# A change to a kernel

A Trainium2 kernel in raw Bass. Each change is traced through the code before it is run; then its result is given, and at the end why.

## The inputs

The reference program's inputs, by name, type and shape:

~~~text
x: float32 [32, 64, 256]
cond_256: float32 [32, 64]
mask_SxS_bk1: bool [64, 64]
L0_cond_Wq: float32 [256, 256]
L0_cond_Wk: float32 [256, 256]
L0_cond_Wv: float32 [256, 256]
L0_cond_Wo: float32 [256, 256]
L0_cond_rms_scale: float32 [256]
L0_cond_Wc: float32 [512, 64]
L0_cond_bc: float32 [512]
L0_ffn_router_w: float32 [8, 256]
L0_ffn_w1: float32 [8, 1024, 256]
L0_ffn_b1: float32 [8, 1024]
L0_ffn_w2: float32 [8, 256, 1024]
L0_ffn_b2: float32 [8, 256]
L1_cond_rms_w: float32 [256]
L1_cond_wg_W: float32 [256, 8]
L1_cond_wg_b: float32 [8]
L1_cond_gg_W: float32 [64, 8]
L1_cond_gg_b: float32 [8]
L1_cond_W1: float32 [8, 256, 512]
L1_cond_b1: float32 [8, 512]
L1_cond_W2: float32 [8, 512, 512]
L1_cond_b2: float32 [8, 512]
L1_cond_W3: float32 [8, 512, 256]
L1_cond_b3: float32 [8, 256]
L1_ffn_norm_w: float32 [256]
L1_ffn_wq: float32 [256, 2048]
L1_ffn_keys: float32 [8, 64, 2, 128]
L1_ffn_expert_down: float32 [4096, 256]
L1_ffn_expert_up: float32 [4096, 256]
~~~

## The kernel

This version passes the check below. Parts that the changes do not touch are left out, as marked.

~~~python
from contextlib import ExitStack
import numpy as np
import concourse.bass as bass
from concourse import mybir
F32 = mybir.dt.float32
BF16 = mybir.dt.bfloat16
U32 = mybir.dt.uint32
I32 = mybir.dt.int32
U8 = mybir.dt.uint8
ALU = mybir.AluOpType
ACT = mybir.ActivationFunctionType
AX = mybir.AxisListType
P = 128
BATCH, SEQ, D = 32, 64, 256
TOK = BATCH * SEQ
NT = TOK // P
KD = D // P
HEADS, DH = 16, 16
COND = 64
NE, TOPK = 8, 2
F0 = 1024
M1 = 512
GT = TOPK * NT + NE - 1
PH, PKEYS, PDK = 8, 64, 128
PE_N = PKEYS * PKEYS
BIG = 1e30
ROUND = 1.5 * 2 ** 23
REG = 4096
NA = 4
NG = TOK // 512
NC, G2, SUB = PE_N // P, 2 * P, 16
GROUPS = TOK // G2
SPLIT = 4
PART = PE_N // SPLIT
BLOCKS = [(0, 1, 16), (1, 1, 8), (2, 2, 5), (4, 4, 3), (8, 8, 1)]
FIRST = [0] * 17
for _a0, _na, _nb in BLOCKS:
    for _a in range(_a0, _a0 + _na):
        FIRST[_a + 1] = FIRST[_a] + _nb
NCAND = FIRST[16]
class Own:
    def __init__(self, sem):
        self.sem, self.n = sem, 0
    def up(self):
        self.n += 1
        return self.sem, 1
class Space:
    pass
def bcast(a, names, shape, /, **sizes):
    return a.rearrange(names, **sizes).to_broadcast(shape)
def memory(nc, root):
    m = Space()
    def sb(name, shape, dt=F32):
        return root.enter_context(nc.sbuf_tensor(name, shape, dt))
    m.banks = root.enter_context(nc.psum_tensor("banks", [P, 8, 512], F32))
# ... lines 56 to 62 left out
    m.iotag = sb("iotag", [P, GT, NE])
# ... lines 64 to 81 left out
    m.rows_in = nc.dram_tensor("rows_in", [TOK, D], F32, kind="Internal").ap()
    m.rows_out = nc.dram_tensor("rows_out", [GT * P, D], F32, kind="Internal").ap()
# ... lines 84 to 102 left out
    m.before = sb("before", [P, NT, NE])
# ... lines 104 to 116 left out
    m.xg = [sb(f"xg{n}", [P, D]) for n in range(3)]
# ... lines 118 to 120 left out
    def carver(at):
        def carve(*shape):
            nonlocal at
            n = int(np.prod(shape))
            piece, at = m.weights[:, at:at + n], at + n
            if len(shape) == 1:
                return piece
            names = " ".join(f"d{j}" for j in range(len(shape)))
            return piece.rearrange(f"p ({names}) -> p {names}", **{f"d{j}": shape[j] for j in range(len(shape))})
        return carve
    carve = carver((NE - NA) * REG)
# ... lines 132 to 151 left out
    m.rows_hot = [m.hs[k][:, :].bitcast(BF16).rearrange("p (i j) -> p i j", j=P) for k in range(TOPK)]
    m.tiles_hot = [m.ht[k][:, 0:3 * NT * GT // 2].bitcast(BF16).rearrange("p (m i j) -> p m i j", m=3, j=GT) for k in range(TOPK)]
    m.first0 = [m.weights[:, x * REG:x * REG + 2048].rearrange("p (c f) -> p c f", c=KD) for x in range(NE - 3, NE)]
    m.first1 = [m.weights[:, x * REG:x * REG + 3072] for x in range(NE - 4, NE)]
    m.mixb = [m.hs[n // 4][:, (n % 4) * D:(n % 4 + 1) * D] for n in range(8)]
    carve = carver(0)
    m.hid = carve(NC, G2)
    m.hidf = m.hid.rearrange("p c t -> p (c t)")
    m.wqp = m.hidf[:, 0:4096].rearrange("p (g n) -> p g n", g=2 * PH)
    m.keyp = m.hidf[:, 4096:5120].rearrange("p (g n) -> p g n", g=2 * PH)
    m.mixb2 = [m.hidf[:, 5120 + n * D:5120 + (n + 1) * D] for n in range(8)]
    m.downT = carve(KD, PE_N)
    m.up = carve(NC, D)
    m.wkey = carve(KD, 2 * PH * PKEYS)
    m.xnT = carve(KD, TOK)
    m.placed = carve(P * SUB // 2).bitcast(BF16).rearrange("p (t a) -> p t a", t=SUB)
    m.iota_hi = m.iotag[:, :, :].rearrange("p j e -> p (j e)")[:, 0:NC * SUB // 2].bitcast(BF16).rearrange("p (a t) -> p a t", t=SUB)
    m.iota_lo = m.iotap[:, 0:P // 2].bitcast(BF16)
    attf = m.att[:, :, :].rearrange("p n d -> p (n d)")
    m.lo, m.hi, m.hw = [], [], []
    for n in range(2):
        o = n * 2048
        m.lo.append(attf[:, o:o + 1024].bitcast(BF16).rearrange("p (t a) -> p t a", t=SUB))
        m.hi.append(attf[:, o + 1024:o + 1280].bitcast(BF16).rearrange("p (a t) -> p a t", t=SUB))
        m.hw.append(attf[:, o + 1280:o + 2048].bitcast(BF16).rearrange("p (m a t) -> p m a t", m=3, t=SUB))
    m.sims, m.rest = [m.ht[0][:, :], m.tokens4[:, :]], m.ht[1][:, :]
    s0, s1 = m.hs[0][:, :], m.hs[1][:, :]
    m.top = s0[:, 0:256]
    m.topi = s0[:, 256:512].bitcast(U32)
    m.w16 = s0[:, 512:640]
    m.j16 = s0[:, 640:768].bitcast(U32)
    m.packs = s1[:, 0:384]
    m.di = s1[:, 384:512].bitcast(BF16).rearrange("p (s m h) -> p s m h", s=2, m=16)
    m.key_f = s1[:, 512:768]
    m.i1h = s1[:, 768:832].bitcast(BF16)
    m.i2h = s1[:, 832:896].bitcast(BF16)
    m.q_h = s1[:, 896:960].bitcast(BF16)
    m.cand = m.ybias_f[:, 0:432].rearrange("p (h j) -> p h j", h=PH)
    m.cand2 = m.ybias_f[:, 432:864].rearrange("p (h j) -> p h j", h=PH)
    lk = m.ybias_f[:, 864:2048].bitcast(BF16)
    edges = [m.thr[:, :, :].rearrange("p e m -> p (e m)").bitcast(BF16), m.xg[1][:, P * 3 // 2:D].bitcast(BF16)]
    m.ta, m.tm, m.td = (a.rearrange("p (m h) -> p m h", h=PH) for a in (edges[0][:, 0:P], edges[0][:, P:2 * P], edges[1]))
    m.cmp = carve(16 * P // 2).bitcast(BF16).rearrange("p (m n) -> p m n", m=16)
    m.prod = lk[:, 0:2048].rearrange("p (m n) -> p m n", m=16)
    m.prod2 = m.rest.bitcast(BF16).rearrange("p (m n) -> p m n", m=16)
    m.jh = lk[:, 2048:2176]
    m.bh = lk[:, 2176:2304]
    m.turn = [m.xg[0][:, n * P:(n + 1) * P].bitcast(BF16).rearrange("p (a n) -> p a n", a=2) for n in range(2)]
    m.wpart = [m.xg[1 + n][:, 0:P * 3 // 2].bitcast(BF16).rearrange("p (a n) -> p a n", a=3) for n in range(2)]
    m.wres = s0[:, 768:1024].rearrange("p (a n) -> p a n", a=2)
    m.sum8 = m.ybias_f[:, 0:512].bitcast(BF16).rearrange("p (m n) -> p m n", m=8)
    return m
SEMAPHORES = """
dve_own act_own pool_own
consts hmask_ready vbd_zero iotax_ready
ld_wq ld_wkvo ld_xt0 ld_xt1 ld_mask ld_x ld_small ld_w0 ld_w1 ld_rows ld_bias ld_keys ld_down ld_up
qk_proj qk_copied kbd_made v_proj v_copied scored masked nmx_ready exps_done rsum_read probs_ready
turned_p pts_copied weighed ots_copied out_proj att_kept squared
ssq_scaled sqrt_done ones_set cond_wide mod_done att_modulated att_turned xnt_copied logits_done
score_ready summed counted placed rows_ready inverse_summed slots_ready tiles_ready inverse_ready gate_diff gate_exp gate_ready
ld_first0 ld_first1 ld_first2 ld_second0 ld_second1 ld_second2 ld_second3
ld_xg0 ld_xg1 ld_xg2 st_ys0 st_ys1
x_turned xgt_copied h_done bcol_ready h_gelu y_done ys_ready
ld_mix0 ld_mix1 ld_mix2 ld_mix3 ld_mix4 ld_mix5 ld_mix6 ld_mix7 mixed
# ... lines 216 to 221 left out
def semaphores(nc, root):
    return {n: root.enter_context(nc.semaphore(n)) for n in SEMAPHORES}
def constants_pool(e, m, s, own):
# ... lines 225 to 237 left out
    e.iota(m.iotag[:, :, :], [[1, GT], [0, NE]], base=0, channel_multiplier=0,
           allow_small_or_imprecise_dtypes=True).then_inc(s["consts"], 1)
    e.memset(m.hmask[:, :, :], 1.0).then_inc(*own.up())
    e.wait_ge(own.sem, own.n)
    e.affine_select(out=m.hmask[:, :, 0], in_=m.hmask[:, :, 0], compare_op=ALU.is_ge, fill=0.0,
                    base=0, pattern=[[-DH, 8]], channel_multiplier=1).then_inc(*own.up())
    e.wait_ge(own.sem, own.n)
    e.affine_select(out=m.hmask[:, :, 0], in_=m.hmask[:, :, 0], compare_op=ALU.is_ge, fill=0.0,
                    base=DH - 1, pattern=[[DH, 8]], channel_multiplier=-1).then_inc(s["hmask_ready"], 1)
    for vs in m.vbd:
        for v in vs:
            e.memset(v, 0.0).then_inc(s["vbd_zero"], 1)
def load_last0(e, m, s, io, x):
    e.dma_start(m.weights[:, x * REG + 2048:(x + 1) * REG].rearrange("p (c f) -> p c f", c=F0 // P),
                io["w2T"][x].rearrange("(c p) f -> p c f", p=P)).then_inc(s["ld_w0"], 16)
def load_last1(e, m, s, io, x):
    e.dma_start(m.weights[:, x * REG + 3072:(x + 1) * REG].rearrange("p (c f) -> p c f", c=M1 // P),
                io["W3"][x].rearrange("(c p) f -> p c f", p=P)).then_inc(s["ld_w1"], 16)
# ... lines 256 to 280 left out
B_S, B_T, B_O, B_W = 0, 2, 5, 6
PROJ = (4, 7)
def attention_sp(e, m, s, io):
    for g in range(2, NG):
        e.wait_ge(s["v_proj"], 2 * (4 * (g - 2) + 3) + 2)
        e.dma_start(m.xt[g % 2][:, :, :], io["xT"][:, g * 512:(g + 1) * 512].rearrange("(c p) t -> p c t", p=P)
                    ).then_inc(s[f"ld_xt{g % 2}"], 16)
def attention_pe(e, m, s):
    banks, ident = m.banks, m.ident
    taken, turn = [None, None], 0
    def projection_bank(sem, value):
        nonlocal turn
        turn += 1
        before, taken[turn % 2] = taken[turn % 2], (s[sem], value)
        if before:
            e.wait_ge(*before)
        return PROJ[turn % 2]
    def queries_keys(g, part):
        w, c = (m.wq, m.wk)[part // KD], part % KD
        b = projection_bank("qk_copied", 4 * g + part + 1)
        if part == 0:
            if g == 0:
                e.wait_ge(s["ld_wq"], 16)
            e.wait_ge(s[f"ld_xt{g % 2}"], 16 * (g // 2 + 1))
        if g == 0 and part == KD:
            e.wait_ge(s["ld_wkvo"], 48)
        for k in range(KD):
            i = e.matmul(banks[:, b, :], w[:, k, c * P:(c + 1) * P], m.xt[g % 2][:, k, :], start=(k == 0), stop=(k == KD - 1))
        i.then_inc(s["qk_proj"], 1)
    def values(i):
        xg, tl = m.xt[(i // 4) % 2], (i % 4) * P
        for bb in range(2):
            t0 = tl + bb * SEQ
            vb = projection_bank("v_copied", 2 * i + bb + 1)
            for par in range(2):
                for k in range(KD):
                    q = e.matmul(banks[par * SEQ:(par + 1) * SEQ, vb, 0:P], xg[:, k, t0:t0 + SEQ],
                                 m.wv[:, k, par * P:(par + 1) * P], start=(k == 0), stop=(k == KD - 1))
            q.then_inc(s["v_proj"], 1)
    def scores(i):
        g, tl = i // 4, (i % 4) * P
        e.wait_ge(s["kbd_made"], i + 1)
        if i > 0:
            e.wait_ge(s["masked"], i)
        for bb in range(2):
            for c in range(KD):
                q = e.matmul(banks[bb * SEQ:(bb + 1) * SEQ, B_S + c, :], m.qt[g % 2][:, c, tl + bb * SEQ:tl + (bb + 1) * SEQ],
                             m.kbd[bb][:, c, :, :].rearrange("p h t -> p (h t)"), start=True, stop=True)
        q.then_inc(s["scored"], 1)
    def turned_probabilities(i):
        e.wait_ge(s["probs_ready"], i + 1)
        if i > 0:
            e.wait_ge(s["pts_copied"], i)
        for hp in range(8):
            q = e.transpose(banks[:, B_T + hp // 4, (hp % 4) * P:(hp % 4 + 1) * P],
                            m.prb[i % 2][:, 2 * hp:2 * hp + 2, :].rearrange("p h t -> p (h t)"), ident[:, :])
        q.then_inc(s["turned_p"], 1)
    def weigh_values(i):
        e.wait_ge(s["pts_copied"], i + 1)
        e.wait_ge(s["v_copied"], 2 * i + 2)
        if i > 0:
            e.wait_ge(s["ots_copied"], i)
        for bb in range(2):
            for hp in range(8):
                r, c = 32 * (hp % 4), (hp // 4) * P
                q = e.matmul(banks[r:r + 32, B_O, c + bb * SEQ:c + (bb + 1) * SEQ], m.vbd[i % 3][bb][:, hp, :],
                             m.pts[:, hp, bb * SEQ:(bb + 1) * SEQ], start=True, stop=True, tile_position=(0, r))
        q.then_inc(s["weighed"], 1)
    def output(i):
        e.wait_ge(s["ots_copied"], i + 1)
        if i > 0:
            e.wait_ge(s["att_kept"], i)
        for c in range(KD):
            q = e.matmul(banks[:, B_W, 0:D], m.ots[:, c, :], m.wo[:, c, :], start=(c == 0), stop=(c == KD - 1))
        q.then_inc(s["out_proj"], 1)
    for part in range(4):
# ... lines 357 to 360 left out
    for part in range(3):
# ... lines 362 to 376 left out
def attention_dve(e, m, s, own):
    banks = m.banks
    e.wait_ge(s["ld_mask"], 32)
    e.tensor_scalar(m.mneg[:, 0, :], m.mask8, -BIG, None, ALU.mult)
    e.tensor_scalar(m.scm[0][:, 0, :], m.mask8, -1.0, 1.0, ALU.mult, ALU.add).then_inc(*own.up())
    e.wait_ge(own.sem, own.n)
    e.tensor_reduce(m.valid[:, 0:1], m.scm[0][:, 0, :], AX.X, ALU.max).then_inc(*own.up())
    e.wait_ge(own.sem, own.n)
    e.reciprocal(m.valid[:, 1:2], m.valid[:, 0:1]).then_inc(*own.up())
    e.wait_ge(own.sem, own.n)
    e.tensor_tensor(m.valid[:, 2:3], m.valid[:, 0:1], m.valid[:, 1:2], ALU.mult).then_inc(*own.up())
    e.wait_ge(own.sem, own.n)
    e.wait_ge(s["hmask_ready"], 1)
    def keys(i):
        g, tl = i // 4, (i % 4) * P
        e.wait_ge(s["qk_copied"], 4 * g + 4)
        if i > 0:
            e.wait_ge(s["scored"], i)
        for bb in range(2):
            t0 = tl + bb * SEQ
            for c in range(KD):
                q = e.tensor_tensor(m.kbd[bb][:, c, :, :], m.kt[g % 2][:, c:c + 1, t0:t0 + SEQ].to_broadcast([P, 8, SEQ]),
                                    m.hmask[:, :, :].to_broadcast([P, 8, SEQ]), ALU.mult)
        q.then_inc(s["kbd_made"], 1)
# ... lines 401 to 414 left out
    value_turn, turn = {}, 4
# ... lines 416 to 427 left out
    def exponents(i):
        n = i % 2
        e.wait_ge(s["scored"], i + 1)
        if i > 1:
            e.wait_ge(s["exps_done"], i - 1)
        e.tensor_tensor(m.scm[n], banks[:, B_S:B_S + 2, :].rearrange("p a (h t) -> p (a h) t", h=8),
                        m.mneg[:, :, :].to_broadcast([P, HEADS, SEQ]), ALU.add).then_inc(s["masked"], 1)
        e.wait_ge(s["masked"], i + 1)
        e.tensor_reduce(m.mx[:, n, :], m.scm[n], AX.X, ALU.max).then_inc(*own.up())
        e.wait_ge(own.sem, own.n)
        e.tensor_scalar(m.nmx[:, n, :], m.mx[:, n, :], -(DH ** -0.5), None, ALU.mult).then_inc(s["nmx_ready"], 1)
    def take_weighed(i):
        e.wait_ge(s["weighed"], i + 1)
        if i > 0:
            e.wait_ge(s["out_proj"], i)
        e.tensor_copy(m.ots.rearrange("p c t -> p (c t)"), banks[:, B_O, 0:2 * P]).then_inc(s["ots_copied"], 1)
    def normalise(i):
        n = i % 2
        e.wait_ge(s["exps_done"], i + 1)
        e.reciprocal(m.rinv[:, n, :], m.rsum[:, n, :]).then_inc(s["rsum_read"], 1)
        e.wait_ge(s["rsum_read"], i + 1)
        e.tensor_scalar(m.rinv[:, n, :], m.rinv[:, n, :], m.valid[:, 2:3], None, ALU.mult).then_inc(*own.up())
        e.wait_ge(own.sem, own.n)
        e.tensor_tensor(m.prb[n], m.prb[n], bcast(m.rinv[:, n, :], "p (h o) -> p h o", [P, HEADS, SEQ], o=1),
                        ALU.mult).then_inc(s["probs_ready"], 1)
    def keep_output(i):
        e.wait_ge(s["out_proj"], i + 1)
        e.tensor_copy(m.att[:, i, :], banks[:, B_W, 0:D]).then_inc(s["att_kept"], 1)
# ... lines 456 to 473 left out
def attention_act(e, m, s, own):
    banks = m.banks
    turn = 0
    def take_projection(g, part):
        dst, c = (m.qt, m.kt)[part // KD], part % KD
        e.wait_ge(s["qk_proj"], 4 * g + part + 1)
        if g >= 2 and part == 0:
            e.wait_ge(s["scored"], 4 * (g - 2) + 4)
        e.copy(dst[g % 2][:, c, :], banks[:, PROJ[turn % 2], :]).then_inc(s["qk_copied"], 1)
    def exponentials(i):
        n = i % 2
        e.wait_ge(s["nmx_ready"], i + 1)
        if i > 1:
            e.wait_ge(s["turned_p"], i - 1)
            e.wait_ge(s["rsum_read"], i - 1)
        for h in range(HEADS):
            q = e.activation(m.prb[n][:, h, :], m.scm[n][:, h, :], ACT.Exp, bias=m.nmx[:, n, h:h + 1],
                             scale=DH ** -0.5, accum_out=m.rsum[:, n, h:h + 1])
        q.then_inc(s["exps_done"], 1)
    def take_turned(i):
        e.wait_ge(s["turned_p"], i + 1)
        if i > 0:
            e.wait_ge(s["weighed"], i)
        e.copy(m.pts[:, 0:4, :].rearrange("p h t -> p (h t)"), banks[:, B_T, :])
        e.copy(m.pts[:, 4:8, :].rearrange("p h t -> p (h t)"), banks[:, B_T + 1, :]).then_inc(s["pts_copied"], 1)
    def square(i):
        e.wait_ge(s["att_kept"], i + 1)
        if i > 0:
            e.wait_ge(s["squared"], i)
        e.activation(m.sqj, m.att[:, i, :], ACT.Square, accum_out=m.ssq[:, i:i + 1]).then_inc(s["squared"], 1)
    for part in range(4):
# ... lines 505 to 508 left out
    for part in range(3):
# ... lines 510 to 523 left out
def scale_sums_dve(e, s, dst, src, eps, own):
    e.tensor_scalar(dst, src, 1.0 / D, eps, ALU.mult, ALU.add).then_inc(s["ssq_scaled"], 1)
def root_act(e, s, dst, n):
    e.wait_ge(s["ssq_scaled"], n)
    e.activation(dst, dst, ACT.Sqrt).then_inc(s["sqrt_done"], 1)
def invert_dve(e, s, dst, n, own):
    e.wait_ge(s["sqrt_done"], n)
    e.reciprocal(dst, dst).then_inc(*own.up())
    e.wait_ge(own.sem, own.n)
def modulation_pe(e, m, s, smalls):
    banks = m.banks
    def modulate(i):
        n = i % 2
        e.wait_ge(s["cond_wide"], i + 1)
        if i == 0:
            e.wait_ge(s["ld_small"], smalls)
        if i > 1:
            e.wait_ge(s["att_modulated"], i - 1)
        e.matmul(banks[:, n, :], m.condx[0:COND + 1, n, :], m.modw[:, :], start=True, stop=True).then_inc(s["mod_done"], 1)
    def logits(i):
        e.wait_ge(s["xnt_copied"], i + 1)
        for c in range(KD):
            q = e.matmul(banks[:, 4, i * NE:(i + 1) * NE], m.xnt[:, i % 2, c, :], m.rw[:, c, :], start=(c == 0), stop=(c == KD - 1))
        q.then_inc(s["logits_done"], 1)
# ... lines 548 to 564 left out
def modulation_dve(e, m, s, own):
    banks = m.banks
# ... lines 567 to 573 left out
    for i in range(NT):
        n = i % 2
        e.wait_ge(s["mod_done"], i + 1)
        e.scalar_tensor_tensor(m.gmod[:, n, :], banks[:, n, D:2 * D], 1.0, m.rsbc[:, :], ALU.add, ALU.mult).then_inc(*own.up())
        e.wait_ge(own.sem, own.n)
        e.scalar_tensor_tensor(m.att[:, i, :], m.att[:, i, :], m.rms[:, i:i + 1], m.gmod[:, n, :],
                               ALU.mult, ALU.mult).then_inc(*own.up())
        e.wait_ge(own.sem, own.n)
        e.tensor_tensor(m.att[:, i, :], m.att[:, i, :], banks[:, n, 0:D], ALU.add).then_inc(s["att_modulated"], 1)
    e.wait_ge(s["logits_done"], NT)
    e.tensor_copy(m.logit[:, :, :].rearrange("p a b -> p (a b)"), banks[:, 4, 0:NT * NE]).then_inc(s["score_ready"], 1)
def modulation_act(e, m, s, own):
    def widen(i):
        n = i % 2
        if i > 1:
            e.wait_ge(s["mod_done"], i - 1)
        e.copy(m.condx[0:COND + 1, n, :].rearrange("p (b s) -> p b s", b=2),
               bcast(m.silu1[:, 2 * i:2 * i + 2], "p (b s) -> p b s", [COND + 1, 2, SEQ], s=1)).then_inc(s["cond_wide"], 1)
    root_act(e, s, m.rms[:, :], 1)
    e.wait_ge(s["ld_small"], 15 * 16)
# ... lines 594 to 598 left out
    for i in range(NT):
# ... lines 600 to 603 left out
        if i > 1:
            e.wait_ge(s["logits_done"], i - 1)
        e.copy(m.xnt[:, n, :, :].rearrange("p c t -> p (c t)"), m.banks[:, 2 + n, 0:2 * P]).then_inc(s["xnt_copied"], 1)
def store_rows_sp(e, m, s, src, ready, n0):
    for i in range(0, NT, 4):
        e.wait_ge(s[ready], n0 + i + 4)
        e.dma_start(m.rows_in[i * P:(i + 4) * P, :].rearrange("(n p) d -> p n d", p=P), src[:, i:i + 4, :]).then_inc(s["ld_rows"], 16)
def route_dve(e, m, s, r, own):
    banks, score = m.banks, m.logit
# ... lines 613 to 629 left out
    for w, dst in zip((1, 2, 4, 8), (m.before[:, :, :], m.sums[:, :, :]) * 2):
# ... lines 631 to 633 left out
        src = dst
    e.tensor_tensor(m.before[:, :, :], m.sums[:, :, :], m.both[:, :, :], ALU.subtract).then_inc(s["summed"], 1)
    e.wait_ge(s["counted"], r + 1)
    e.tensor_tensor(m.thr[:, :, :], bcast(banks[:, 5, 0:NE], "p (a o) -> p a o", [P, NE, 16], o=1), m.iota16[:, :, :],
# ... lines 638 to 642 left out
    for w, dst in zip((1, 2, 4), (m.upto_e[:, :], m.base_e[:, :], m.upto_e[:, :])):
# ... lines 644 to 646 left out
        src = dst
    e.tensor_tensor(m.base_e[:, :], m.upto_e[:, :], m.ntile[:, :], ALU.subtract).then_inc(*own.up())
    based = own.n
    e.tensor_tensor(m.te[:, :, :], m.iotag[:, :, :], bcast(m.upto_e[:, :], "p (o a) -> p o a", [P, GT, NE], o=1),
# ... lines 651 to 656 left out
    placed = own.n
# ... lines 658 to 691 left out
def route_pe(e, m, s, r):
    banks = m.banks
# ... lines 694 to 696 left out
    e.matmul(banks[:, 4, 0:NT * NE], m.ones[:, :], m.before[:, :, :].rearrange("p a b -> p (a b)"), start=False, stop=True
             ).then_inc(s["placed"], 1)
    for k in range(TOPK):
        e.wait_ge(s["rows_ready"], TOPK * r + k + 1)
# ... lines 701 to 705 left out
def expert_of(e, m, j):
    return e.value_load(m.tile_e[0:1, j:j + 1], min_val=0, max_val=NE - 1)
def fetch_pool(e, m, s, j, taken, r):
    n = j % 3
    if j >= 3:
        e.wait_ge(s[taken], j - 2)
    e.indirect_dma_start(m.xg[n][:, :], None, m.rows_in[:, :], bass.IndirectOffsetOnAxis(ap=m.inverse[:, j:j + 1], axis=0)
                         ).then_inc(s[f"ld_xg{n}"], 16)
XG_LOADS = [len(range(n, GT, 3)) for n in range(3)]
YS_STORES = [len(range(n, GT, 2)) for n in range(2)]
B_X, B_H, B_Y = 0, 1, 5
def experts0_pool(e, m, s):
    e.wait_ge(s["ld_rows"], 16 * 4)
    e.wait_ge(s["inverse_ready"], 1)
    for j in range(GT):
        fetch_pool(e, m, s, j, "x_turned", 0)
def experts0_pe(e, m, s):
    banks = m.banks
    def inputs(j):
        e.wait_ge(s[f"ld_xg{j % 3}"], 16 * (j // 3 + 1))
        if j > 0:
            e.wait_ge(s["xgt_copied"], j)
        for c in range(KD):
            q = e.transpose(banks[:, B_X, c * P:(c + 1) * P], m.xg[j % 3][:, c * P:(c + 1) * P], m.ident[:, :])
        q.then_inc(s["x_turned"], 1)
    def outputs(j):
        x = expert_of(e, m, j)
        by = B_Y + j % 2
        e.wait_ge(s["h_gelu"], j + 1)
        if j > 1:
            e.wait_ge(s["ys_ready"], j - 1)
        for c in range(F0 // P):
            q = e.matmul(banks[:, by, 0:D], m.ht[j % 2][:, c * P:(c + 1) * P], m.weights[:, bass.ds(x * REG + 2048 + c * D, D)],
                         start=(c == 0), stop=(c == F0 // P - 1))
        q.then_inc(s["y_done"], 1)
# ... lines 741 to 763 left out
    banks = m.banks
    def inputs(j):
        e.wait_ge(s["x_turned"], j + 1)
        if j > 1:
            e.wait_ge(s["h_done"], 2 * (j - 1))
        e.tensor_copy(m.xnt[:, j % 2, :, :].rearrange("p c t -> p (c t)"), banks[:, B_X, 0:D]).then_inc(s["xgt_copied"], 1)
    def outputs(j):
        x = expert_of(e, m, j)
        e.wait_ge(s["y_done"], j + 1)
        if j > 1:
            e.wait_ge(s[f"st_ys{j % 2}"], 16 * (j // 2))
        e.tensor_tensor(m.ys[j % 2][:, :], banks[:, B_Y + j % 2, 0:D], m.ybias_f[:, bass.ds(x * D, D)], ALU.add).then_inc(s["ys_ready"], 1)
# ... lines 776 to 788 left out
    banks = m.banks
# ... lines 790 to 800 left out
def store_ys_sp(e, m, s, j, ready):
    e.wait_ge(s[ready], j + 1)
    e.dma_start(m.rows_out[j * P:(j + 1) * P, :], m.ys[j % 2][:, :]).then_inc(s[f"st_ys{j % 2}"], 16)
def load_first0(e, m, s, io, j):
    x = expert_of(e, m, j)
    e.dma_start(m.first0[j % 3], io["w1T"][bass.ds(x, 1), :, :].rearrange("o (c p) f -> p (o c) f", p=P)
                ).then_inc(s[f"ld_first{j % 3}"], 16)
def experts0_sp(e, m, s, io):
    e.wait_ge(s["tiles_ready"], 1)
    for j in range(3):
        load_first0(e, m, s, io, j)
    for j in range(1, GT + 1):
        if j + 2 < GT:
            e.wait_ge(s["h_done"], 2 * j)
            load_first0(e, m, s, io, j + 2)
        store_ys_sp(e, m, s, j - 1, "ys_ready")
        if j % NT == 0:
            e.wait_ge(s["y_done"], j)
            load_last1(e, m, s, io, j // NT - 1)
def mix_pool(e, m, s, bufs, r):
    for n in range(2):
        e.wait_ge(s[f"st_ys{n}"], 16 * YS_STORES[n] * (r + 1))
    for i in range(NT):
        for k in range(TOPK):
            n = (i * TOPK + k) % 8
            if i >= 4:
                e.wait_ge(s["mixed"], NT * r + i - 3)
            e.indirect_dma_start(bufs[n], None, m.rows_out[:, :], bass.IndirectOffsetOnAxis(ap=m.slots[:, k, i:i + 1], axis=0)
                                 ).then_inc(s[f"ld_mix{n}"], 16)
def mix_landed(e, s, i, k, r):
    n = (i * TOPK + k) % 8
    e.wait_ge(s[f"ld_mix{n}"], 16 * (4 * r + i // 4 + 1))
def gates0_dve(e, m, s, own):
    e.tensor_tensor(m.slot_f[:, 0, :], m.top8[:, :, 1], m.top8[:, :, 0], ALU.subtract).then_inc(s["gate_diff"], 1)
    e.wait_ge(s["gate_exp"], 1)
    e.tensor_scalar(m.slot_f[:, 0, :], m.slot_f[:, 1, :], 1.0, None, ALU.add).then_inc(*own.up())
    e.wait_ge(own.sem, own.n)
    e.reciprocal(m.gate[:, :, 0], m.slot_f[:, 0, :]).then_inc(*own.up())
    e.wait_ge(own.sem, own.n)
    e.tensor_tensor(m.gate[:, :, 1], m.gate[:, :, 0], m.slot_f[:, 1, :], ALU.mult).then_inc(*own.up())
def gates0_act(e, m, s):
    e.wait_ge(s["gate_diff"], 1)
    e.activation(m.slot_f[:, 1, :], m.slot_f[:, 0, :], ACT.Exp).then_inc(s["gate_exp"], 1)
# ... lines 844 to 857 left out
def mix0_sp(e, m, s, io):
    e.wait_ge(s["y_done"], GT)
    for x in range(GT // NT, NE):
        load_last1(e, m, s, io, x)
    store_rows_sp(e, m, s, m.x_sb, "mixed", 0)
    e.wait_ge(s["ys_ready"], GT)
    e.dma_start(m.ybias[:, :, :], bcast(io["m3"], "(a e) d -> a e d", [P, NE, D], a=1)).then_inc(s["ld_bias"], 16)
def gating_pe(e, m, s):
    banks = m.banks
    def logits(i):
        e.wait_ge(s["xnt_copied"], NT + i + 1)
        if i == 0:
            e.wait_ge(s["wgr_ready"], 1)
        for c in range(KD):
            q = e.matmul(banks[:, 4, i * NE:(i + 1) * NE], m.xnt[:, i % 2, c, :], m.wgr[:, c, :], start=(c == 0), stop=(c == KD - 1))
        q.then_inc(s["logits_done"], 1)
    e.wait_ge(s["ys_ready"], GT)
    e.wait_ge(s["h_gelu"], GT)
    for i in range(NT):
        n = i % 2
        e.wait_ge(s["cond_gate"], i + 1)
        e.matmul(banks[:, 5, i * NE:(i + 1) * NE], m.condx[:, n, :], m.gg1[:, :], start=True, stop=True).then_inc(s["gate_soft"], 1)
        e.wait_ge(s["mixed"], i + 1)
        if i > 1:
# ... lines 882 to 888 left out
def gating_act(e, m, s):
    for n in range(2):
        e.wait_ge(s[f"st_ys{n}"], 16 * YS_STORES[n])
    for i in range(NT):
# ... lines 893 to 899 left out
        e.copy(m.condx[:, n, :].rearrange("p (b s) -> p b s", b=2),
               bcast(m.cond1[:, 2 * i:2 * i + 2], "p (b s) -> p b s", [COND + 2, 2, SEQ], s=1)).then_inc(s["cond_gate"], 1)
        e.wait_ge(s["x1_turned"], i + 1)
        if i > 1:
            e.wait_ge(s["logits_done"], NT + i - 1)
        e.copy(m.xnt[:, n, :, :].rearrange("p c t -> p (c t)"), m.banks[:, 2 + n, 0:2 * P]).then_inc(s["xnt_copied"], 1)
    root_act(e, s, m.rms[:, :], 2)
    e.wait_ge(s["smx_ready"], 1)
    e.activation(m.logit[:, :, :], m.logit[:, :, :], ACT.Exp).then_inc(s["gate_exp"], 1)
def gating_dve(e, m, s, own):
    banks, score = m.banks, m.logit
# ... lines 911 to 915 left out
    e.wait_ge(s["logits_done"], 2 * NT)
    e.tensor_tensor(score[:, :, :], by8(4), rows8(m.rms[:, :]), ALU.mult).then_inc(*own.up())
    e.wait_ge(own.sem, own.n)
    e.wait_ge(s["gate_soft"], NT)
# ... lines 920 to 922 left out
    e.wait_ge(own.sem, own.n)
    e.tensor_tensor(score[:, :, :], score[:, :, :], rows8(m.smx[:, :]), ALU.subtract).then_inc(s["smx_ready"], 1)
    e.wait_ge(s["gate_exp"], 2)
    e.tensor_reduce(m.smx[:, :], score[:, :, :], AX.X, ALU.add).then_inc(*own.up())
    e.wait_ge(own.sem, own.n)
    e.reciprocal(m.smx[:, :], m.smx[:, :]).then_inc(*own.up())
    e.wait_ge(own.sem, own.n)
    e.tensor_tensor(score[:, :, :], score[:, :, :], rows8(m.smx[:, :]), ALU.mult).then_inc(s["score_ready"], 1)
A_X, A_H1, A_H2, A_Y = 0, 1, 3, 5
FIRST1 = 4
FIRST1_LOADS = [len(range(n, GT, FIRST1)) for n in range(FIRST1)]
def experts1_pool(e, m, s):
    e.wait_ge(s["ld_rows"], 2 * 16 * 4)
    e.wait_ge(s["inverse_ready"], 2)
    for j in range(GT):
        fetch_pool(e, m, s, j, "xb_turned", 1)
def experts1_pe(e, m, s):
    banks = m.banks
    x = {}
    def inputs(j):
        n = j % 3
        e.wait_ge(s[f"ld_xg{n}"], 16 * (XG_LOADS[n] + j // 3 + 1))
        if j > 0:
            e.wait_ge(s["xbt_copied"], j)
        for c in range(KD):
            q = e.transpose(banks[:, A_X, c * P:(c + 1) * P], m.xg[n][:, c * P:(c + 1) * P], m.ident[:, :])
        q.then_inc(s["xb_turned"], 1)
    def hidden(j, bank, src, chunks, offset, done):
        w = m.first1[j % FIRST1][:, offset:offset + chunks * M1].rearrange("p (k f) -> p k f", k=chunks)
        for c in range(M1 // P):
            for k in range(chunks):
                q = e.matmul(banks[:, bank, c * P:(c + 1) * P], w[:, k, c * P:(c + 1) * P], src(k),
                             start=(k == 0), stop=(k == chunks - 1))
        q.then_inc(s[done], 1)
# ... lines 957 to 986 left out
    banks = m.banks
    def inputs(j):
        e.wait_ge(s["xb_turned"], j + 1)
        if j > 1:
            e.wait_ge(s["h1_done"], j - 1)
        e.tensor_copy(m.xnt[:, j % 2, :, :].rearrange("p c t -> p (c t)"), banks[:, A_X, 0:D]).then_inc(s["xbt_copied"], 1)
# ... lines 993 to 1023 left out
def experts1_act(e, m, s):
    banks = m.banks
    for j in range(GT):
        n = j % 2
        e.wait_ge(s["h1_done"], j + 1)
        e.wait_ge(s["bcol1_ready"], j + 1)
        if j > 1:
            e.wait_ge(s["h2_done"], j - 1)
        for c in range(4):
            q = e.activation(m.ht[n][:, c * P:(c + 1) * P], banks[:, A_H1 + n, c * P:(c + 1) * P], ACT.Relu, bias=m.bcol[:, n, c:c + 1])
        q.then_inc(s["h1_relu"], 1)
def load_first1(e, m, s, io, j):
    x, w = expert_of(e, m, j), m.first1[j % FIRST1]
    e.dma_start(w[:, 0:1024].rearrange("p (c f) -> p c f", c=KD),
                io["W1"][bass.ds(x, 1), :, :].rearrange("o (c p) f -> p (o c) f", p=P)).then_inc(s[f"ld_second{j % FIRST1}"], 16)
    e.dma_start(w[:, 1024:3072].rearrange("p (c f) -> p c f", c=M1 // P),
                io["W2"][bass.ds(x, 1), :, :].rearrange("o (c p) f -> p (o c) f", p=P)).then_inc(s[f"ld_second{j % FIRST1}"], 16)
# ... lines 1041 to 1053 left out
B_SIM, B_HID, B_G, B_OUT, B_TR = 0, 1, 3, 5, 7
NQ, NS = 8, P // SUB
CQ = NC // NQ
SIMILAR_AT = (2, 3)
TURN_AT = 5
NEXT_QUOTA = (24, 24, 6, 6, 200)
LATER_QUOTA = (0, 0, 0, 0, 0, 24, 24, 24)
WEIGHTS_AT = (3, 5, 7, 8, 9, 10, 11, 12)
def norms_pe(e, m, s):
    banks = m.banks
# ... lines 1064 to 1084 left out
def norms_act(e, m, s):
    for c in range(KD):
        for half in range(2):
            e.wait_ge(s["wkey_done"], 2 * c + half + 1)
            e.copy(m.wkey[:, c, half * 512:(half + 1) * 512], m.banks[:, 2 * c + half, :]).then_inc(s["wkey_copied"], 1)
    for n in range(2):
        e.wait_ge(s[f"st_ys{n}"], 2 * 16 * YS_STORES[n])
    def group(q):
        root_act(e, s, m.rms[:, 4 * q:4 * q + 4], 3 + q)
        for i in range(4 * q, 4 * q + 4):
            e.wait_ge(s["n_turned"], i + 1)
            for c in range(KD):
                x = e.activation(m.xnT[:, c, i * P:(i + 1) * P], m.banks[:, 4 + i % 2, c * P:(c + 1) * P],
                                 ACT.Copy, scale=m.normw[:, c:c + 1])
            x.then_inc(s["xn_ready"], 1)
# ... lines 1100 to 1110 left out
def norms_dve(e, m, s, own, selection):
    e.tensor_copy(m.gate[:, :, :], m.top8[:, :, 0:TOPK])
    def edges():
        e.wait_ge(s["y1_done"], GT)
        for k in range(16):
            e.memset(m.ta[:, k, :], float(FIRST[k]))
            e.memset(m.tm[:, k, :], float(k))
            e.memset(m.td[:, k, :], float(FIRST[k] - FIRST[k - 1]) if k else 0.0).then_inc(*own.up())
        e.wait_ge(own.sem, own.n)
    def group(q):
        e.wait_ge(s["squared"], 2 * NT + 4 * q + 4)
        scale_sums_dve(e, s, m.rms[:, 4 * q:4 * q + 4], m.ssq[:, 4 * q:4 * q + 4], 1e-5, own)
        invert_dve(e, s, m.rms[:, 4 * q:4 * q + 4], 3 + q, own)
        for i in range(4 * q, 4 * q + 4):
            e.tensor_scalar(m.att[:, i, :], m.att[:, i, :], m.rms[:, i:i + 1], None, ALU.mult).then_inc(s["scaled_n"], 1)
    edges()
    for i in range(NT):
        mix_landed(e, s, i, 0, 1)
        e.tensor_scalar(m.att[:, i, :], m.mixb2[(2 * i) % 8], m.gate[:, i, 0:1], None, ALU.mult).then_inc(*own.up())
        e.wait_ge(own.sem, own.n)
        mix_landed(e, s, i, 1, 1)
# ... lines 1132 to 1135 left out
        if i > 4:
            advance(selection, 10)
    group(NT // 4 - 1)
def norms_sp(e, m, s, io):
    for c, i in enumerate(WEIGHTS_AT):
        e.wait_ge(s["mixed"], NT + i + 1)
        o = c % SPLIT * PART
        if c < SPLIT:
            e.dma_start(m.downT[:, :, o:o + PART], io["downT"][:, o:o + PART].rearrange("(k p) n -> p k n", p=P)
                        ).then_inc(s["ld_down"], 16)
        else:
            e.dma_start(m.up[:, o // P:(o + PART) // P, :], io["up"][o:o + PART, :].rearrange("(c p) n -> p c n", p=P)
                        ).then_inc(s["ld_up"], 16)
def iotax_pool(e, m, s):
    e.wait_ge(s["y1_done"], GT)
    e.iota(m.iota_hi, [[1, NC], [0, SUB]], base=0, channel_multiplier=0, allow_small_or_imprecise_dtypes=True)
    e.iota(m.iota_lo, [[1, P]], base=0, channel_multiplier=0, allow_small_or_imprecise_dtypes=True).then_inc(s["iotax_ready"], 1)
def similar_pe(e, m, s, i, half):
    k = 2 * i + half
    if k == 0:
        e.wait_ge(s["wkey_copied"], 4)
    else:
        e.wait_ge(s["sims_copied"], k)
    e.wait_ge(s["xn_ready"], i + 1)
    for c in range(KD):
        q = e.matmul(m.banks[:, B_SIM, :], m.xnT[:, c, i * P:(i + 1) * P], m.wkey[:, c, half * 512:(half + 1) * 512],
                     start=(c == 0), stop=(c == KD - 1))
    q.then_inc(s["sims_done"], 1)
def similar_act(e, m, s, i, half):
    e.wait_ge(s["sims_done"], 2 * i + half + 1)
    if i > 1:
        e.wait_ge(s["sims_taken"], i - 1)
    e.copy(m.sims[i % 2][:, half * 512:(half + 1) * 512], m.banks[:, B_SIM, :]).then_inc(s["sims_copied"], 1)
def select_dve(e, m, s, own, i):
    def top16(vals, idxs, src, spare):
# ... lines 1171 to 1221 left out
    placed = own.n
# ... lines 1223 to 1227 left out
    def compare(position, edge):
        e.tensor_tensor(by_rank(m.cmp), bcast(position, "p (o r h) -> p o r h", [P, 16, 16, PH], o=1, h=PH),
                        every_rank(edge), ALU.is_ge).then_inc(*own.up())
    def products(dst, steps):
        e.tensor_tensor(by_rank(dst), by_rank(m.cmp), every_rank(steps), ALU.mult).then_inc(*own.up())
        return own.n
    def halve(src, dst, w, ready):
        e.wait_ge(own.sem, ready)
        if w > 1:
            e.tensor_tensor(dst[:, 0:w, :], src[:, 0:2 * w:2, :], src[:, 1:2 * w:2, :], ALU.add).then_inc(*own.up())
        else:
            e.tensor_tensor(dst, src[:, 0, :], src[:, 1, :], ALU.add).then_inc(*own.up())
        return own.n
    yield
    e.wait_ge(own.sem, placed)
    compare(m.jh, m.ta)
    yield
# ... lines 1245 to 1255 left out
    e.wait_ge(own.sem, b)
    e.tensor_tensor(m.bh, m.jh, m.bh, ALU.subtract).then_inc(*own.up())
    column = own.n
    e.wait_ge(own.sem, k)
    e.tensor_scalar(m.q_h, m.i1h, float(PKEYS // 2), None, ALU.is_ge).then_inc(*own.up())
    upper = own.n
    yield
    e.wait_ge(own.sem, column)
    compare(m.bh, m.tm)
    compared = own.n
    e.wait_ge(own.sem, upper)
    e.scalar_tensor_tensor(m.packs[:, P:2 * P], m.q_h, -float(PKEYS // 2), m.i1h, ALU.mult, ALU.add)
    yield "chain"
    e.wait_ge(own.sem, compared)
    b = products(m.prod, m.di[:, 1, :, :])
    yield "chain"
    for src, dst, w in ((m.prod, m.sum8, 8), (m.sum8, m.prod, 4), (m.prod, m.sum8, 2), (m.sum8, m.i2h, 1)):
        b = halve(src, dst, w, b)
        yield "chain"
    e.wait_ge(own.sem, b)
    e.scalar_tensor_tensor(m.packs[:, 2 * P:3 * P], m.q_h, float(PKEYS), m.i2h, ALU.mult, ALU.add).then_inc(s["packs_ready"], 1)
def rest_parts_dve(e, m, s, own, i):
    wpart = m.wpart[i % 2]
    e.wait_ge(s["turn_copied"], i + 1)
    e.tensor_tensor(m.wres[:, 0, :], m.banks[:, B_TR, 0:P], wpart[:, 0, :], ALU.subtract).then_inc(s["rest_taken"], 1)
    yield
    e.wait_ge(s["rest_taken"], i + 1)
    e.tensor_copy(wpart[:, 1, :], m.wres[:, 0, :]).then_inc(*own.up())
    made = own.n
    yield
    e.wait_ge(own.sem, made)
    e.tensor_tensor(m.wres[:, 1, :], m.wres[:, 0, :], wpart[:, 1, :], ALU.subtract).then_inc(*own.up())
    made = own.n
    yield
    e.wait_ge(own.sem, made)
    e.tensor_copy(wpart[:, 2, :], m.wres[:, 1, :]).then_inc(s["kept"], 1)
def advance(work, n):
    for _ in range(n):
        next(work, None)
def keyed_pe(e, m, s):
    banks = m.banks
    def outputs(i, q):
        if q == 0:
            e.wait_ge(s["weighed_hid"], NS * (i + 1))
            if i == 0:
                e.wait_ge(s["ld_up"], 16 * SPLIT)
            if i > 1:
                e.wait_ge(s["out_added"], i - 1)
        for c in range(CQ * q, CQ * (q + 1)):
            x = e.matmul(banks[:, B_OUT + i % 2, 0:D], m.hid[:, c, i % 2 * P:(i % 2 + 1) * P], m.up[:, c, :],
                         start=(c == 0), stop=(c == NC - 1))
        x.then_inc(s[f"out{i % 2}_done"], 1)
# ... lines 1308 to 1320 left out
        x.then_inc(s["hid_done"], 1)
    def turn_over(i):
        e.wait_ge(s["packs_ready"], i + 1)
        if i > 0:
            e.wait_ge(s["rest_taken"], i)
        for k in range(3):
            x = e.transpose(banks[:, B_TR, k * P:(k + 1) * P], m.packs[:, k * P:(k + 1) * P], m.ident[:, :])
        x.then_inc(s["packs_turned"], 1)
    def spread(i, k, tokens):
        n, step = k % 2, NS * i + k
        if tokens[0] == 0:
            e.wait_ge(s["hot_ready"], step + 1)
            if step > 1:
                e.wait_ge(s["weighed_hid"], step - 1)
        for t in tokens:
            for part in range(3):
                x = e.matmul(banks[:, B_G + n, t * NC:(t + 1) * NC], m.lo[n][:, t, :], m.hw[n][:, part, :, t],
                             start=(part == 0), stop=(part == 2))
        if t == SUB - 1:
            x.then_inc(s["g_done"], 1)
    for q in range(NQ):
        hidden(0, q)
    turn_over(0)
    for i in range(NT):
        for k in range(NS):
            spread(i, k, range(0, SUB // 2))
            if i > 0:
                outputs(i - 1, k)
            spread(i, k, range(SUB // 2, SUB))
            if i + 1 < NT:
                hidden(i + 1, k)
                if k == TURN_AT:
                    turn_over(i + 1)
# ... lines 1354 to 1356 left out
        outputs(NT - 1, q)
def keyed_act(e, m, s):
    banks = m.banks
    def gelu(i, q):
        k, slot = NQ * i + q, slice(i % 2 * P, (i % 2 + 1) * P)
        e.wait_ge(s["hid_done"], k + 1)
        if i > 1:
            e.wait_ge(s[f"out{i % 2}_done"], NQ * (i // 2 - 1) + q + 1)
        elif k == 0:
            e.wait_ge(s["mixed"], 2 * NT)
        e.activation(m.hid[:, CQ * q:CQ * (q + 1), slot], banks[:, B_HID + k % 2, :].rearrange("p (c t) -> p c t", c=CQ),
                     ACT.Gelu).then_inc(s["gelu_done"], 1)
    def place(i, k):
        step = NS * i + k
        e.wait_ge(s["turn_copied"], i + 1)
        if step > 0:
            e.wait_ge(s["lo_made"], step)
        e.copy(m.placed, bcast(m.turn[i % 2][:, 1, k * SUB:(k + 1) * SUB], "p (t o) -> p t o", [P, SUB, P], o=1)
               ).then_inc(s["lo_places"], 1)
    def turn_over(i):
        e.wait_ge(s["packs_turned"], i + 1)
        if i > 1:
            e.wait_ge(s["weighed_hid"], NS * (i - 1))
        e.copy(m.wpart[i % 2][:, 0, :], banks[:, B_TR, 0:P])
        e.copy(m.turn[i % 2].rearrange("p a n -> p (a n)"), banks[:, B_TR, P:3 * P]).then_inc(s["turn_copied"], 1)
    for q in range(NQ):
        gelu(0, q)
    turn_over(0)
    place(0, 0)
    place(0, 1)
    for i in range(NT):
        for k in range(NS):
            if k + 2 < NS:
                place(i, k + 2)
            elif i + 1 < NT:
                place(i + 1, k + 2 - NS)
            if i + 1 < NT:
                gelu(i + 1, k)
                if k == TURN_AT:
                    turn_over(i + 1)
            if i + 2 < NT and k in SIMILAR_AT:
                similar_act(e, m, s, i + 2, SIMILAR_AT.index(k))
def keyed_dve(e, m, s, own, selections):
    banks = m.banks
    def spread(i, k):
        n, step = k % 2, NS * i + k
        cols = slice(k * SUB, (k + 1) * SUB)
        e.wait_ge(s["kept"], i + 1)
        if step == 0:
            e.wait_ge(s["iotax_ready"], 1)
            e.wait_ge(s["n_turned"], NT)
        elif step > 1:
            e.wait_ge(s["g_done"], step - 1)
        e.tensor_tensor(m.hi[n], m.iota_hi, bcast(m.turn[i % 2][:, 0, cols], "p (o t) -> p o t", [P, NC, SUB], o=1),
                        ALU.is_equal).then_inc(*own.up())
        e.wait_ge(s["lo_places"], step + 1)
        e.tensor_tensor(m.lo[n], m.placed, bcast(m.iota_lo, "p (o a) -> p o a", [P, SUB, P], o=1), ALU.is_equal
                        ).then_inc(s["lo_made"], 1)
        e.wait_ge(own.sem, own.n)
        e.tensor_tensor(m.hw[n], bcast(m.hi[n], "p (o a) t -> p o a t", [P, 3, NC, SUB], o=1),
                        bcast(m.wpart[i % 2][:, :, cols], "p m (o t) -> p m o t", [P, 3, NC, SUB], o=1), ALU.mult
                        ).then_inc(s["hot_ready"], 1)
    def weigh(i, k):
        t0 = (i % 2) * P + k * SUB
        e.wait_ge(s["g_done"], NS * i + k + 1)
        e.wait_ge(s["gelu_done"], NQ * (i + 1))
        e.tensor_tensor(m.hid[:, :, t0:t0 + SUB], m.hid[:, :, t0:t0 + SUB],
                        banks[:, B_G + k % 2, :].rearrange("p (t c) -> p c t", c=NC), ALU.mult).then_inc(s["weighed_hid"], 1)
    def add_out(i):
        e.wait_ge(s[f"out{i % 2}_done"], NQ * (i // 2 + 1))
        e.tensor_tensor(m.x_sb[:, i, :], m.x_sb[:, i, :], banks[:, B_OUT + i % 2, 0:D], ALU.add).then_inc(s["out_added"], 1)
    for kind in selections[0]:
        if kind == "chain":
            advance(selections[1], 6)
    rest = rest_parts_dve(e, m, s, own, 0)
    for _ in rest:
        advance(selections[1], 6)
# ... lines 1434 to 1453 left out
def keyed_sp(e, m, s, out):
    for i in range(NT):
        e.wait_ge(s["out_added"], i + 1)
        e.dma_start(out[i * P:(i + 1) * P, :], m.x_sb[:, i, :]).then_inc(s["ld_store"], 16)
    e.wait_ge(s["ld_store"], 16 * NT)
# ... lines 1459 to 1463 left out
        def pool_program(e):
            constants_pool(e, m, s, pool)
            experts0_pool(e, m, s)
            mix_pool(e, m, s, m.mixb, 0)
            experts1_pool(e, m, s)
            mix_pool(e, m, s, m.mixb2, 1)
            iotax_pool(e, m, s)
        def sp_program(e):
            attention_sp(e, m, s, io)
            store_rows_sp(e, m, s, m.att, "att_modulated", 0)
            e.wait_ge(s["logits_done"], NT)
            for x in range(NE - NA, NE):
                load_last0(e, m, s, io, x)
            experts0_sp(e, m, s, io)
            mix0_sp(e, m, s, io)
            experts1_sp(e, m, s, io)
            norms_sp(e, m, s, io)
            keyed_sp(e, m, s, out)
        def pe_program(e):
            attention_pe(e, m, s)
            modulation_pe(e, m, s, smalls)
            route_pe(e, m, s, 0)
            experts0_pe(e, m, s)
            gating_pe(e, m, s)
            route_pe(e, m, s, 1)
            experts1_pe(e, m, s)
            norms_pe(e, m, s)
            keyed_pe(e, m, s)
# ... lines 1492 to 1504 left out
        def act_program(e):
            attention_act(e, m, s, act)
            modulation_act(e, m, s, act)
            gates0_act(e, m, s)
            experts0_act(e, m, s)
            gating_act(e, m, s)
            experts1_act(e, m, s)
            norms_act(e, m, s)
            keyed_act(e, m, s)
# ... lines 1514 to 1518 left out
def layout(i):
    A = {k: np.asarray(v) for k, v in i.items()}
    x = A["x"].reshape(TOK, D)
    def cols(b):
        return b.reshape(NE, -1, P).transpose(2, 0, 1)
    order = np.arange(PE_N).reshape(2, PKEYS // 2, PKEYS).transpose(1, 0, 2).reshape(-1)
# ... lines 1525 to 1541 left out
def kernel(**inputs):
    from concourse import bacc
    from concourse.bass_utils import run_bass_kernel_spmd
    arrays = layout(inputs)
    nc = bacc.Bacc("TRN2", target_bir_lowering=False, num_devices=1)
    io = {n: nc.dram_tensor(f"in_{n}", a.shape, mybir.dt.from_np(a.dtype), kind="ExternalInput").ap()
          for n, a in arrays.items()}
    out = nc.dram_tensor("out_0", [TOK, D], F32, kind="ExternalOutput").ap()
    build(nc, io, out)
    r = run_bass_kernel_spmd(nc, [{f"in_{n}": a for n, a in arrays.items()}], core_ids=[0])
    return r.results[0]["out_0"].reshape(BATCH, SEQ, D)
~~~

## The check

Each version is built for the chip and then run in the instruction-level simulator with its race detector on. The run must end, and the outputs must be finite and agree with the reference within bounds. A version can fail by a data race, a semaphore race, a deadlock, NaN or inf, wrong values, a read of memory that it has not written, or a refusal by the build. The simulator fills memory that was never written with NaN and refuses most reads of bytes that still belong to an earlier tile.

## Change 1, to the kernel above

~~~diff
--- before.py
+++ after.py
@@ -28,7 +28,7 @@
 REG = 4096
 NA = 4
 NG = TOK // 512
-NC, G2, SUB = PE_N // P, 2 * P, 16
+NC, G2, SUB, SET = PE_N // P, 2 * P, 16, 4
 GROUPS = TOK // G2
 SPLIT = 4
 PART = PE_N // SPLIT
@@ -165,15 +165,15 @@
     m.wkey = carve(KD, 2 * PH * PKEYS)
     m.xnT = carve(KD, TOK)
     m.placed = carve(P * SUB // 2).bitcast(BF16).rearrange("p (t a) -> p t a", t=SUB)
-    m.iota_hi = m.iotag[:, :, :].rearrange("p j e -> p (j e)")[:, 0:NC * SUB // 2].bitcast(BF16).rearrange("p (a t) -> p a t", t=SUB)
+    m.iota_hi = m.iotag[:, :, :].rearrange("p j e -> p (j e)")[:, 0:NC * SET // 2].bitcast(BF16)
     m.iota_lo = m.iotap[:, 0:P // 2].bitcast(BF16)
     attf = m.att[:, :, :].rearrange("p n d -> p (n d)")
     m.lo, m.hi, m.hw = [], [], []
     for n in range(2):
         o = n * 2048
         m.lo.append(attf[:, o:o + 1024].bitcast(BF16).rearrange("p (t a) -> p t a", t=SUB))
-        m.hi.append(attf[:, o + 1024:o + 1280].bitcast(BF16).rearrange("p (a t) -> p a t", t=SUB))
-        m.hw.append(attf[:, o + 1280:o + 2048].bitcast(BF16).rearrange("p (m a t) -> p m a t", m=3, t=SUB))
+        m.hi.append(attf[:, o + 1024:o + 1280].bitcast(BF16).rearrange("p (g n) -> p g n", g=SUB // SET))
+        m.hw.append(attf[:, o + 1280:o + 2048].bitcast(BF16).rearrange("p (g m n) -> p g m n", g=SUB // SET, m=3))
     m.sims, m.rest = [m.ht[0][:, :], m.tokens4[:, :]], m.ht[1][:, :]
     s0, s1 = m.hs[0][:, :], m.hs[1][:, :]
     m.top = s0[:, 0:256]
@@ -1148,7 +1148,7 @@
                         ).then_inc(s["ld_up"], 16)
 def iotax_pool(e, m, s):
     e.wait_ge(s["y1_done"], GT)
-    e.iota(m.iota_hi, [[1, NC], [0, SUB]], base=0, channel_multiplier=0, allow_small_or_imprecise_dtypes=True)
+    e.iota(m.iota_hi, [[1, NC], [0, SET]], base=0, channel_multiplier=0, allow_small_or_imprecise_dtypes=True)
     e.iota(m.iota_lo, [[1, P]], base=0, channel_multiplier=0, allow_small_or_imprecise_dtypes=True).then_inc(s["iotax_ready"], 1)
 def similar_pe(e, m, s, i, half):
     k = 2 * i + half
@@ -1333,9 +1333,8 @@
             if step > 1:
                 e.wait_ge(s["weighed_hid"], step - 1)
         for t in tokens:
-            for part in range(3):
-                x = e.matmul(banks[:, B_G + n, t * NC:(t + 1) * NC], m.lo[n][:, t, :], m.hw[n][:, part, :, t],
-                             start=(part == 0), stop=(part == 2))
+            x = e.matmul(bcast(banks[:, B_G + n, t * NC:(t + 1) * NC], "p (o c) -> p o c", [P, 3, NC], o=1), m.lo[n][:, t, :],
+                         m.hw[n][:, t // SET].rearrange("p m (c t) -> p m c t", t=SET)[:, :, :, t % SET], start=True, stop=True)
         if t == SUB - 1:
             x.then_inc(s["g_done"], 1)
     for q in range(NQ):
@@ -1407,15 +1406,18 @@
             e.wait_ge(s["n_turned"], NT)
         elif step > 1:
             e.wait_ge(s["g_done"], step - 1)
-        e.tensor_tensor(m.hi[n], m.iota_hi, bcast(m.turn[i % 2][:, 0, cols], "p (o t) -> p o t", [P, NC, SUB], o=1),
+        e.tensor_tensor(m.hi[n].rearrange("p g (c t) -> p g c t", t=SET),
+                        bcast(m.iota_hi, "p (o c t) -> p o c t", [P, SUB // SET, NC, SET], o=1, t=SET),
+                        bcast(m.turn[i % 2][:, 0, cols], "p (g o t) -> p g o t", [P, SUB // SET, NC, SET], o=1, t=SET),
                         ALU.is_equal).then_inc(*own.up())
         e.wait_ge(s["lo_places"], step + 1)
         e.tensor_tensor(m.lo[n], m.placed, bcast(m.iota_lo, "p (o a) -> p o a", [P, SUB, P], o=1), ALU.is_equal
                         ).then_inc(s["lo_made"], 1)
         e.wait_ge(own.sem, own.n)
-        e.tensor_tensor(m.hw[n], bcast(m.hi[n], "p (o a) t -> p o a t", [P, 3, NC, SUB], o=1),
-                        bcast(m.wpart[i % 2][:, :, cols], "p m (o t) -> p m o t", [P, 3, NC, SUB], o=1), ALU.mult
-                        ).then_inc(s["hot_ready"], 1)
+        for part in range(3):
+            x = e.tensor_tensor(m.hw[n][:, :, part, :].rearrange("p g (c t) -> p g c t", t=SET), m.hi[n].rearrange("p g (c t) -> p g c t", t=SET),
+                            bcast(m.wpart[i % 2][:, part, cols], "p (g o t) -> p g o t", [P, SUB // SET, NC, SET], o=1, t=SET), ALU.mult)
+        x.then_inc(s["hot_ready"], 1)
     def weigh(i, k):
         t0 = (i % 2) * P + k * SUB
         e.wait_ge(s["g_done"], NS * i + k + 1)
~~~

### Trace

1. The hunks, in order.
   - Constants: `SET = 4` is added.
   - Memory: `m.iota_hi` shrinks to a flat `[P, NC * SET]` bf16 view. `m.hi[n]` becomes `p g n` and `m.hw[n]` becomes `p g m n`, in the same bytes of `m.att`.
   - `iotax_pool`: the pattern becomes `[[1, NC], [0, SET]]`.
   - `keyed_pe.spread`: three accumulating matmuls per token become one. Its output repeats the same 32 columns of bank `B_G + n` three times.
   - `keyed_dve.spread`: the comparison has shape `[P, 4, 32, 4]`. The single `hw` multiply becomes three, and the last increments `hot_ready`.

2. Constants and sizes. `NC` is 4096/128 = 32, `SUB` is 16 and `SUB // SET` is 4.
   - `iota_hi` takes 32*4/2 = 64 fp32 words, that is 128 bf16 values. It took 256 words before.
   - `hi` takes words 1024 to 1280 of its 2048-word slot, 512 bf16 values. Viewed with g=4, n is 128 = 32*4.
   - `hw` takes 768 words, 1536 bf16 values, and 4*3*128 = 1536.
   - The two slots stay disjoint, and nothing grows.

3. Does every moved reader use the new layout of `iota_hi`? Pool writes value c into positions 4c to 4c+3, since the inner pattern has step 0 and count 4. The product 32*4 equals the 128 destination elements. DVE reads the view as `p (o c t)` with t=4 and repeats it over g, so `[g, c, t]` reads c. The read at step 0 still follows `e.wait_ge(s["iotax_ready"], 1)`, whose increment is on the later iota. Each Pool core serves its own partitions of both iotas in program order. The write pattern is flat where the operand was three-dimensional before; element order is identical. This closes on the counts.

4. Does the comparison match tokens correctly? `m.turn[i % 2][:, 0, cols]` has 16 columns. With o=1 and t=4 it is `[P, 4, 1, 4]`, repeated to `[P, 4, 32, 4]`. Token 0 is g=0, t=0; token 7 is g=1, t=3; token 15 is g=3, t=3. The output `hi[g, c*4+t]` therefore holds the indicator for token 4g+t and high index c. Three free dimensions with the partition dimension fit the four-dimensional operand, and all inputs are SBUF operands of the same start partition.

5. Do the three products land where PE reads them? For part 0, 1 and 2, the destination `m.hw[n][:, :, part, :]` has g step 384, c step 4 and t step 1. PE takes `m.hw[n][:, t // SET]`, then splits n and picks `t % SET`. For t=7, that is group 1, inner 3: parts at 384, 512 and 640 plus 4c+3. DVE wrote exactly those for token 7. For t=15 the last element is 1152+256+31*4+3 = 1535, the end of the buffer. The index closes.

6. Does the single `hot_ready` increment cover all three products? Only the third has an increment. The Trainium skill's TensorE and PSUM pages give DVE as a strict FIFO, and its VectorE page has each instruction wait for the earlier pipe to empty. The products write disjoint areas and read `hi`, which `e.wait_ge(own.sem, own.n)` has ordered after the comparison. The third product's completion follows the first two. The count stays one per step: at step 0 it reaches 1, at step 17 it reaches 18, and at 8*16-1 = 127 it reaches 128. PE waits `step + 1`.

7. Can slot reuse race? At step 2 DVE overwrites `hi[0]` and `hw[0]` after `g_done >= 1`. That increment is on the last token's matmul of step 0, which follows `hot_ready` for that step. PE matmuls complete in program order. At step 127 it needs `g_done >= 126`, covering step 125 in the same slot. The PSUM bank is protected by `weighed_hid >= step - 1`. At step 2 this needs 1, so step 0 has been consumed. No semaphore value changes here.

8. Is the shape of the new matmul legal? The stationary is `lo[n][:, t, :]`, 128 by 128 bf16. The moving operand is `[128, 3, 32]`, 96 columns. The output is `[128, 3, 32]` with steps 0 and 1, starting at column 32t of one bank. For t=15 it covers columns 480 to 511. It stays inside the 2 KiB bank and below 512 columns. No printed rule refuses step 0 on the output.

9. What value does such a matmul leave? The old code ran part 0 with `start=True`, then parts 1 and 2 with `start=False`. The column sum was therefore lo.T times (w0 + w1 + w2). The new instruction has `start=True, stop=True` over all 96 columns. Streaming column c, column 32+c and column 64+c all address the same PSUM word, 32t+c. The question is whether the second and third are added.

10. The Trainium skill's PSUM page describes the `first_mm` flag as clearing the region's bits, and then setting bits while overwriting the output elements with the result directly. Adding where a bit is set belongs to an instruction without that flag. By that description, repeats in one flagged matmul each overwrite, and the last, part 2, survives. The skill does not state separately what repeated output addresses do. An implementation that clears once and then tests the bit per streamed element would accumulate.

11. The size of the consequence. `turn_over` in `keyed_act` makes `wpart[0]` the bf16 rounding of the weight; `rest_parts_dve` makes `wpart[1]` the bf16 rounding of the residual, and `wpart[2]` the residual after that. Part 2 is of the order of 2^-16 or less of the weight. If it alone survives, the bank holds almost zero for every selected key. `weigh` multiplies `m.hid` by that, `outputs` sums almost nothing, and `add_out` adds almost nothing to `x_sb`. The values are finite, and the last layer's contribution is lost.

12. Could the lost parts be restored elsewhere? `weigh` reads the bank once per step as `p (t c) -> p c t`, and no printed line adds parts 0 and 1. Every token t of every step goes through the same matmul, so the whole output is affected.

13. Weighing. Layouts, counts and reuse of slots close. The riskiest access is the step-0 PSUM output under `start=True`. If each repeated column overwrites, as the flag is described, wrong values are certain on every schedule. If written bits are followed within the instruction, the sum is the old one and the version would pass. The described overwrite rule makes finite wrong output the likelier forecast, with real uncertainty.

Verdict before the run: it gives wrong values (chance of passing: 42 in 100).

### Result

The version was refused by the build.

~~~text
AssertionError: Matmult output 0 (banks): the access pattern [[4096, 128], [0, 3], [1, 32]] ([step, count] pairs, steps in elements) names some elements more than once. No semaphore wait can go between two writes of one instruction, and bass does not define which of them stays (an accumulating DMA loses additions). Name each element once, or split the instruction into several, each waiting for the one before to complete.
  line 1518, in build: pe_program(nc.tensor)
  line 1493, in pe_program: keyed_pe(e, m, s)
  line 1345, in keyed_pe: spread(i, k, range(0, SUB // 2))
  line 1336, in spread: x = e.matmul(bcast(banks[:, B_G + n, t * NC:(t + 1) * NC], "p (o c) -> p o c", [P, 3, NC], o=1), m.lo[n][:, t, :],
~~~

## Trying a fix

The build refuses the output of the new matmul in `keyed_pe.spread`. In `[[4096, 128], [0, 3], [1, 32]]`, 4096 is the partition step of `banks`, 8 times 512, over 128 partitions; `[0, 3]` comes from the output's `bcast` with `o=1`, and `[1, 32]` from `NC`. So 96 moving columns name 32 PSUM words three times. Step 8 found no rule against this; steps 9 and 10 saw the repeated words. The change set it off by folding `part` into one instruction. A repair must write each word once per instruction and still add three parts. A third of the columns per matmul, with `start` only on part 0, does that; distinct output columns would need 1536 words against the bank's 512. The change's DVE and Pool broadcasts repeat inputs only.

~~~diff
--- before.py
+++ after.py
@@ -1334,6 +1334,8 @@
                 e.wait_ge(s["weighed_hid"], step - 1)
         for t in tokens:
-            x = e.matmul(bcast(banks[:, B_G + n, t * NC:(t + 1) * NC], "p (o c) -> p o c", [P, 3, NC], o=1), m.lo[n][:, t, :],
-                         m.hw[n][:, t // SET].rearrange("p m (c t) -> p m c t", t=SET)[:, :, :, t % SET], start=True, stop=True)
+            for part in range(3):
+                x = e.matmul(banks[:, B_G + n, t * NC:(t + 1) * NC], m.lo[n][:, t, :],
+                             m.hw[n][:, t // SET].rearrange("p m (c t) -> p m c t", t=SET)[:, part, :, t % SET],
+                             start=(part == 0), stop=(part == 2))
         if t == SUB - 1:
             x.then_inc(s["g_done"], 1)
~~~

Each matmul now names 32 output words once, and three of them accumulate as in the passing version. The moving view has 32 elements at step 4, in the group that DVE fills. `g_done` still rises once per step, on part 2 of token 15, and no space is added. The remaining risk is a second refusal: the four-dimensional DVE operands, or the flat `iota_hi` under a two-dimensional iota pattern. Both counts agree, so a pass is likely. Chance of passing: 87 in 100.

The patched version passed the check.

The pass confirms that three accumulating matmuls over the new layout are accepted and agree with the reference. It was not run on a chip. The patch cures the fault and gives up only the single matmul per token. One wording is false: "Pool broadcasts repeat inputs only". The `[[1, NC], [0, SET]]` of `e.iota` is a value pattern, with no tensor input. The DVE and Pool hunks passed with the rest, none tested alone.

## Why change 1 failed

An instruction's output may name an element only once; the rule comes from the builder's message. The Trainium skill's DMA page has a like rule for DMA destinations. Before the change, the loop `for part in range(3):` protected these lines: each matmul wrote its columns once, and the adding took place between instructions, the first with the start flag and the other two without.

On a chip. The build refuses this version, so no program exists and nothing reaches a chip.

The trace in hindsight. Step 8 went wrong. It found the step-0 output and closed it with "No printed rule refuses step 0 on the output", so absence of a rule stood in for legality. The DMA page's rule to name each destination element once was a close hint that a builder might check outputs too.

Steps 9 to 12 then argued what the sum would be, a question that is reached only if the instruction is built. The outcome they forecast, part 2 alone surviving, was not run. Step 13 named the right access as the riskiest, but ranked only wrong values and a pass, and left out a refusal.

Step 6 leaned on the pipe emptying. The VectorE page says that this gap is no data-visibility fence and that an instruction which is not held starts earlier, so it does not prove that the first two products have completed. The patched version keeps those products with their one increment, and the check found no fault in them.

To carry over. When a change gives an instruction's output a new access pattern, for example by broadcasting it to fold several accumulating matmuls into one, write out the output's [step, count] pairs. A step of 0 with a count above 1 names elements repeatedly, and so do rows longer than the step between them. This builder refused the repeated output here before the start flag's meaning could matter.
